# A change to a kernel

A Trainium2 kernel in raw Bass. Each change is traced through the code before it is run; then its result is given, and at the end why.

## The inputs

From the reference program:

~~~python
kernel_name = 'mk_adj_ffn_d1_adj_r2_495cfe'
_drawn_inputs = setup_inputs
def setup_inputs(seed: int=0):
    np.random.seed(seed)
    _w = jnp.asarray
    def _rec_inputs():
        import jax
        import jax.numpy as jnp
        _gk = jax.random.key(seed)
        x = 4.136e-05 + 0.9999 * jax.random.normal(jax.random.fold_in(_gk, 1), (2048, 256), jnp.float32)
        _a = jax.random.bernoulli(jax.random.fold_in(_gk, 2), 0.00195312, (2048, 2048))
        _a = jnp.logical_or(_a, jnp.swapaxes(_a, -1, -2))
        _af = _a.astype(jnp.float32)
        adj = _af
        return (x, adj)
    x, adj = _rec_inputs()
    def _L0_gnn_setup():
        import jax, jax.numpy as jnp
        import numpy as np
        N = 8192
        D_IN = 256
        D_OUT = 256
        AVG_DEG = 32.0
        key = jax.random.key(seed)
        k1, k2, k3, k4 = jax.random.split(key, 4)
        p = AVG_DEG / N
        adjacency = (jax.random.uniform(k1, (N, N)) < p).astype(jnp.float32)
        adjacency = jnp.maximum(adjacency, adjacency.T)
        node_degree = jnp.sum(adjacency, axis=1, keepdims=True) + 1.0
        x = jax.random.normal(k2, (N, D_IN), dtype=jnp.float32)
        W = jax.random.normal(k3, (D_IN, D_OUT), dtype=jnp.float32) * (1.0 / np.sqrt(D_IN))
        b = jax.random.normal(k4, (D_OUT,), dtype=jnp.float32) * 0.01
        return {'x': x, 'adjacency': adjacency, 'node_degree': node_degree, 'W': W, 'b': b}
    _L0_gnn_all = _L0_gnn_setup()
    _L0_gnn_in = {k: v for k, v in _L0_gnn_all.items() if k in ('W', 'b')}
    del _L0_gnn_all
    def _L0_ffn_setup():
        import jax, jax.numpy as jnp
        import numpy as np
        E = 8
        K = 1
        D = 256
        I = 1024
        B, T = (2, 1024)
        key = jax.random.key(seed)
        ks = jax.random.split(key, 7)
        s = 0.02
        x = jax.random.normal(ks[0], (B, T, D), jnp.float32)
        gate_w = jax.random.normal(ks[1], (E, D), jnp.float32) * s
        w1 = jax.random.normal(ks[2], (E, I, D), jnp.float32) * s
        w2 = jax.random.normal(ks[3], (E, D, I), jnp.float32) * s
        w3 = jax.random.normal(ks[4], (E, I, D), jnp.float32) * s
        sw1 = jax.random.normal(ks[5], (I, D), jnp.float32) * s
        sw2 = jax.random.normal(ks[6], (D, I), jnp.float32) * s
        return {'x': x, 'gate_w': gate_w, 'w1': w1, 'w2': w2, 'w3': w3, 'sw1': sw1, 'sw2': sw2}
    _L0_ffn_all = _L0_ffn_setup()
    _L0_ffn_in = {k: v for k, v in _L0_ffn_all.items() if k in ('gate_w', 'w1', 'w2', 'w3', 'sw1', 'sw2')}
    del _L0_ffn_all
    return {'x': x, 'adj': adj, 'L0_gnn_W': _L0_gnn_in['W'], 'L0_gnn_b': _L0_gnn_in['b'], 'L0_ffn_gate_w': _L0_ffn_in['gate_w'], 'L0_ffn_w1': _L0_ffn_in['w1'], 'L0_ffn_w2': _L0_ffn_in['w2'], 'L0_ffn_w3': _L0_ffn_in['w3'], 'L0_ffn_sw1': _L0_ffn_in['sw1'], 'L0_ffn_sw2': _L0_ffn_in['sw2']}
def setup_inputs(seed=0):
    import zlib
    import numpy as np
    out = dict(_drawn_inputs(seed))
    spreads = {}
    factors = {'L0_gnn_b': 8.0}
    for name, (base, spread) in spreads.items():
        noise = np.random.default_rng([zlib.crc32(name.encode()), seed]).standard_normal(out[name].shape)
        drawn = base * np.exp(spread * noise) if base else spread * noise
        out[name] = jnp.asarray(drawn.astype(out[name].dtype))
    for name, factor in factors.items():
        out[name] = (out[name] * factor).astype(out[name].dtype)
    return out
~~~

## The kernel

This version passes the check below. Parts that the changes do not touch are left out, as marked.

~~~python
from contextlib import ExitStack
import math
import concourse.bass as bass
from concourse import mybir
F32 = mybir.dt.float32
F32R = mybir.dt.float32r
BF16 = mybir.dt.bfloat16
I32 = mybir.dt.int32
U32 = mybir.dt.uint32
ALU = mybir.AluOpType
ACT = mybir.ActivationFunctionType
AX_X = mybir.AxisListType.X
P = 128
BANK = 512
EPS = 1e-5
def gnn_moe(nc, x_in, adj_t, w_in, b_in, gate_t, experts, sw1_t, sw2_t, out):
    N, D = out.shape
    E = gate_t.shape[1]
    I = sw1_t.shape[1]
    NT = N // P
    KD = D // P
    NI = I // P
    QT = BANK // P
    NQ = NT // QT
    CJ = 2
    NC = NT // CJ
    RAW = 4
    TURN = NT - 4
    AR = 4
    LEAD = 2 * AR
    HALF = 2 * P
    NB = 2 * NQ * NI
    STEPS = NT + E - 1
    WCOL = experts.shape[2]
    W2AT = 2 * KD * I
    EC = 12
    ECW = WCOL // EC
    ER = 4
    EP = [0, W2AT // 4, W2AT, WCOL]
    EUP = W2AT // ECW
    IH = I // BANK
    assert KD == 2 and IH == 2 and NT == NQ * QT and RAW % 2 == 0 and NC % RAW == 0
    ROW = D + 2
    REGION = N + P
    SPARE = E * REGION
    sorted_x = nc.dram_tensor("sorted_x", (SPARE + P, ROW), F32, kind="Internal").ap()
    XR = 4
# ... lines 48 to 50 left out
    def place(name, shape, dtype, at=None):
        n = size[dtype]
        for k in shape[1:]:
            n *= k
        n = (n + 31) // 32 * 32
        where = top if at is None else at
        t = nc.alloc_sbuf_tensor_at(name, shape, dtype, offset=where[0])
        where[0] += n
        assert where[0] <= nc.sbuf_usable_end, (name, where[0])
        return t
# ... lines 61 to 69 left out
    gel_hi = place("gel_hi", [P, 2, HALF], F32R)
    gel_lo = place("gel_lo", [P, 2, HALF], F32R)
# ... lines 72 to 78 left out
    before = place("before", [P, P], BF16)
# ... lines 80 to 156 left out
    LAST = (NQ - 2) * 2 * NI
    EARLY_RANKS_AT, THIRD_RANKS_AT, XF_AT, GATE_AT, RANKS_AT = 9, 9, 8, 11, 14
    DVE_AT = 26
    EARLY, MORE = 4, 8
    FIRST_AT, FIRST_ROWS = EC + 1, 3
    FILLS_AT = 2 * EC - ER
    STORE_FROM = 3 * EC + ER
    with ExitStack() as ctx:
        bank = [ctx.enter_context(nc.psum_tensor(f"bank{i}", [P, BANK], F32)) for i in range(8)]
        def acc(q, it):
            return bank[(4 if q % 2 else 0) + it]
        def other(q):
            return 0 if q % 2 else 4
        def xf_bank(q, b):
            return bank[other(q + 1) + b]
        def gate_bank(q):
            return bank[4 if q == NQ - 1 else other(q + 1) + 2]
        def logit_in(q):
            return bank[(4, 0, 7, 5)[q]][:, 0:QT * 2 * E]
        def rank_in(q, first, n):
            at = QT * 2 * E + first
            return bank[(4, 0, 7, 5)[q]][:, at:at + n]
        def degree_in(q):
            return bank[other(q) + (3 if q > 0 else 1)][:, 0:QT]
        def up_bank(m):
            stage = min(m // (2 * NI), NQ - 2)
            return bank[(4 if m >= (2 * NQ - 1) * NI else other(stage + 1)) + m % 2]
        def shared_bank(hq, k):
            if hq % 2:
                return acc(min(hq // 2 + 1, NQ - 1), 2 + k)
            return bank[other(min(hq // 2, NQ - 2) + 1) + 2 + k]
        def sem(name):
            return ctx.enter_context(nc.semaphore(name))
        x_first = sem("x_first")
        x_loaded = [sem(f"x_loaded{g}") for g in range(NQ)]
        bias_loaded = sem("bias_loaded")
        w_loaded = sem("w_loaded")
        shared_loaded = sem("shared_loaded")
        gate_loaded = sem("gate_loaded")
        adj_loaded = [sem(f"adj_loaded{r}") for r in range(RAW)]
        consts = sem("consts")
        pool_self = sem("pool_self")
        dve_consts = sem("dve_consts")
        split_hi = sem("split_hi")
        split_lo = sem("split_lo")
        sw_hi_ok = sem("sw_hi_ok")
        sw_lo_ok = sem("sw_lo_ok")
        dve_self = sem("dve_self")
        var_ready = sem("var_ready")
# ... lines 206 to 224 left out
        agg_free = sem("agg_free")
# ... lines 226 to 232 left out
        sh_ps = sem("sh_ps")
        sh_gelu = sem("sh_gelu")
        sh_hi = sem("sh_hi")
        sh_lo = sem("sh_lo")
        sh_used = sem("sh_used")
# ... lines 238 to 240 left out
        rank_read = sem("rank_read")
# ... lines 242 to 270 left out
        def hi_part(s):
            return a_hi[:, s, :] if s < AR else a_hi_more[:, s - AR, :]
        def lo_part(s):
            return a_lo[:, s, :] if s < AR else a_lo_more[:, s - AR, :]
        def ring(q):
            return AR if q < 2 else LEAD
        def slot_used(q, j):
            n = q * NT + j
            return n - AR + 1 if q < 2 or (q == 2 and j < AR) else n - LEAD + 1
        def two_tiles(xfT, q, b):
            return xfT[:, q % 2, :, b * HALF:(b + 1) * HALF].rearrange("p k (t n) -> p t k n", t=2)
        def raw_at(e, c):
            slot = c % ER if isinstance(e, int) and e < 2 else c
            return slot, eraw[:, slot, :] if slot < ER else eraw_more[:, slot - ER, :]
        def raws_loaded(e, c):
            if isinstance(e, int) and e < 2:
                return (e * (EC // ER) + (c // ER + 1)) * 16
            return e * 16 + ((2 * (EC // ER) - 1) * 16 if c < ER else -16)
        def shared_piece(i, sw1, sw2):
            if i < 4:
                return sw1[:, i // 2, (i % 2) * BANK:(i % 2 + 1) * BANK]
            return sw2[:, 2 * (i - 4):2 * (i - 3)]
        def piece_bank(i):
            at = bank[(2, 3, 0, 1, 2, 3, 2, 3)[i]][:, :]
            return at if i < 4 else at.rearrange("p (a n) -> p a n", a=2)
        def xsT_in(s):
            if isinstance(s, int) and s == 0:
                return bank[1][:, 0:D]
            if isinstance(s, int) and s == 1:
                return bank[5][:, HALF:HALF + D]
            return bank[7][:, 0:D]
        block = ctx.enter_context(nc.Block())
        @block.sync
        def _(sp):
            def rows_of_x(first, last, loaded):
                sp.dma_start(resid[:, first:last, :], x_in[:, first:last, :]).then_inc(loaded, 16)
            def chunk(q, c, n):
                if n is not None:
                    sp.wait_ge(adj_lo_ok, (n - RAW + 1) * CJ)
                    sp.wait_ge(adj_counted, (n - RAW + 1) * CJ)
                src = adj_t[c * CJ * P:(c + 1) * CJ * P, bass.ds(q * BANK, BANK)]
                sp.dma_start(araw[:, c % RAW, :, :], src.rearrange("(j p) i -> p j i", p=P)
                             ).then_inc(adj_loaded[c % RAW], 16)
# ... lines 314 to 323 left out
            def rows_of_out(first, last):
                sp.dma_start(out[first * P:last * P, :].rearrange("(t p) d -> p t d", p=P), resid[:, first:last, :]
                             ).then_inc(x2_stored, 16)
            sp.wait_ge(sh_free, NT // 2)
            rows_of_out(0, NT // 2)
            for e in range(E):
                for c in range(EC):
# ... lines 331 to 337 left out
                    if e == 2 and c == ER:
                        sp.wait_ge(sh_used, NB)
                    if e > 2:
                        sp.wait_ge(elo_ok, n - EC + 1)
# ... lines 342 to 359 left out
        def _(pool):
            selfs = [0]
            def then_wait(ins):
                selfs[0] += 1
                ins.then_inc(pool_self, 1)
                pool.wait_ge(pool_self, selfs[0])
# ... lines 366 to 387 left out
            pool.iota(step_at[:], pattern=[[P, STEPS]], base=0, channel_multiplier=0,
                      allow_small_or_imprecise_dtypes=True).then_inc(consts, 1)
            def adj_lows(q, first, last):
                for j in range(first, last):
                    adj_low(j % (RAW * CJ), q * NT + j, j % ring(q))
            def adj_low(u, n, s):
                pool.wait_ge(adj_hi_ok, n + 1)
                pool.tensor_tensor(lo_part(s), araw[:, u // CJ, u % CJ, :],
                                   hi_part(s).bitcast(F32), ALU.subtract).then_inc(adj_lo_ok, 1)
            def first_lows():
                for t in range(NT):
                    adj_low(t % (RAW * CJ), t, t % AR)
            def shared_lows(first, n):
                if n == 0:
                    return
                def one(u, m):
                    pool.wait_ge(sh_hi, m + 1)
                    pool.tensor_tensor(gel_lo[:, u, :], gel[:, u, :], gel_hi[:, u, :].bitcast(F32),
                                       ALU.subtract).then_inc(sh_lo, 1)
                if n <= 2:
                    for m in range(first, first + n):
                        one(m % 2, m)
                else:
                    with pool.Fori(0, n // 2) as m:
                        for u in range(2):
                            one(u, m * 2 + (first + u))
            def expert_high(e, slot, h, loaded=ehi_loaded):
                src = experts[bass.ds(e, 1), :, :].rearrange("a p n -> (a p) n")
                pool.dma_start(ering[:, slot, 0, EP[h]:EP[h + 1]], src[:, EP[h]:EP[h + 1]]
                               ).then_inc(loaded[h], 16)
            def end_of(e):
                return pool.value_load(end_i[0:1, bass.ds(e, 1)], min_val=1, max_val=STEPS + 1)
            def low(e, slot, c, first=False):
                if c * ECW in EP:
                    h = EP.index(c * ECW)
                    if first:
                        pool.wait_ge(ehi_first[h], 16)
                    else:
                        pool.wait_ge(ehi_loaded[h], e * 16)
                raw_slot, raw = raw_at(e, c)
                pool.wait_ge(eraw_loaded[raw_slot], raws_loaded(e, c))
                pool.tensor_tensor(ering[:, slot, 1, c * ECW:(c + 1) * ECW], raw,
                                   ering[:, slot, 0, c * ECW:(c + 1) * ECW].bitcast(F32),
                                   ALU.subtract).then_inc(elo_ok, 1)
            def expert(e, slot, last=None, ahead=None, next_at=EC - 3):
                for c in range(EC):
# ... lines 434 to 445 left out
                        expert_high(e + 1, 1 - slot, 0)
                        expert_high(e + 1, 1 - slot, 1)
                        if static:
                            continue
                    low(e, slot, c)
            def exp_of_z(q):
                pool.wait_ge(z_top_ok, q + 1)
                pool.tensor_tensor(weight[:, 2, :], e_base[:], weight[:, 0, :], ALU.pow).then_inc(exp_ok, 1)
            def scatter(q, first, last):
                pool.wait_ge(pos_ok, q + 1)
                for t in range(q * QT + first, q * QT + last):
                    pool.indirect_dma_start(out=sorted_x,
                                            out_offset=bass.IndirectOffsetOnAxis(ap=pos[:, t:t + 1], axis=0),
                                            in_=rows[:, t, :], in_offset=None).then_inc(scattered, 16)
            first_lows()
            adj_lows(1, 0, AR)
            for q in range(1, NQ):
                adj_lows(q, ring(q), NT)
                if q >= 2:
                    scatter(q - 2, 0, QT)
                if q < NQ - 1:
                    for j in range(LEAD):
                        shared_lows((q - 1) * 2 * NI + 2 * j, 2)
                        if j < AR - 1:
                            adj_lows(q + 1, j, j + 1)
                        elif j == AR - 1:
                            exp_of_z(q - 1)
                        else:
                            adj_lows(q + 1, j - 1, j)
                    adj_lows(q + 1, LEAD - 1, LEAD)
            shared_lows(LAST, 2)
            pool.wait_ge(agg_sum, NQ)
            pool.wait_ge(adj_counted, NQ * NT)
            expert_high(0, 0, 0, ehi_first)
            shared_lows(LAST + 2, 1)
            expert_high(0, 0, 1, ehi_first)
            shared_lows(LAST + 3, 2)
            pool.wait_ge(var_eps, 1)
            pool.tensor_tensor(rstd[:], std[:], minus_half[:], ALU.pow).then_inc(last_rstd, 1)
            shared_lows(LAST + 5, 1)
            expert_high(0, 0, 2, ehi_first)
            shared_lows(LAST + 6, 1)
            pool.wait_ge(agg_free, NQ * QT)
            expert_high(1, 1, 0)
            shared_lows(LAST + 7, 1)
            exp_of_z(NQ - 2)
            shared_lows(LAST + 8, 2)
            expert_high(1, 1, 1)
            shared_lows(LAST + 10, 1)
            scatter(2, 0, 1)
            shared_lows(LAST + 11, 1)
# ... lines 497 to 532 left out
        def _(act):
            act.dma_start(w_raw[:], w_in.rearrange("(k p) n -> p k n", p=P)).then_inc(w_loaded, 16)
            def load_table(function):
                act.activation(table_use[:], eps[:], function)
            def stds(k, first=0, last=QT):
                act.wait_ge(var_ready, QT * k + last)
                act.activation(std[:, first:last], mv[:, first:last, 1], ACT.Sqrt, bias=eps[:, 0:1]
                               ).then_inc(std_ready, 1)
            def scaled_rows(t, k):
                act.wait_ge(scale_ready, k)
                act.activation(norm[:, t, :], resid[:, t, :], ACT.Identity, bias=shift[:, t % QT:t % QT + 1],
                               scale=rstd[:, t % QT:t % QT + 1]).then_inc(ln_ready, 1)
            def xn_high(t):
                act.wait_ge(xnT_ps, t + 1)
                if t >= 2:
                    act.wait_ge(z_ps, t - 1)
                act.activation(xnT_hi[:, t % 2], bank[4 + t % 2][:, 0:D].rearrange("p (k n) -> p k n", k=KD),
                               ACT.Copy).then_inc(xnT_hi_ok, 1)
            def z_high(t):
                act.wait_ge(z_ps, t + 1)
                act.activation(zz[:, t, 0, :], bank[6 + t % 2][:, 0:D], ACT.Copy).then_inc(z_hi_ok, 1)
                if t >= QT:
                    act.activation(norm[:, t, :], bank[6 + t % 2][:, 0:D], ACT.Copy).then_inc(z_copied, 1)
            def adj_high(u, loads, used, s):
                act.wait_ge(adj_loaded[u // CJ], loads * 16)
                if used is not None:
                    act.wait_ge(agg_tile, used)
                act.activation(hi_part(s), araw[:, u // CJ, u % CJ, :], ACT.Copy).then_inc(adj_hi_ok, 1)
            act.wait_ge(dve_consts, 1)
            load_table(ACT.Sqrt)
            stds(0, 0, 1)
            act.wait_ge(w_loaded, 16)
            act.activation(w_hi[:], w_raw[:], ACT.Copy).then_inc(split_hi, 1)
            act.dma_start(bias[:], b_in.rearrange("(a d) -> a d", a=1).partition_broadcast(P)
                          ).then_inc(bias_loaded, 16)
            xn_high(0)
            stds(0, 1, QT)
            act.wait_ge(consts, 1)
            act.activation(ident_r[:], ident[:], ACT.Copy).then_inc(split_hi, 1)
            xn_high(1)
            LATER = (6, 9)
# ... lines 574 to 584 left out
                if QT <= t + 3 < NT:
                    scaled_rows(t + 3, (t + 3) // QT)
                if t == LATER[0]:
                    act.dma_start(gate_raw[:], gate_t.rearrange("(k p) n -> p k n", p=P)).then_inc(gate_loaded, 16)
                    act.dma_start(sw1_raw[:], sw1_t.rearrange("(k p) n -> p k n", p=P)).then_inc(shared_loaded, 16)
                elif t == LATER[1]:
                    act.dma_start(sw2_raw[:], sw2_t.rearrange("(k p) n -> p k n", p=P)).then_inc(shared_loaded, 16)
            def adj_highs(q, first, last):
                for j in range(first, last):
                    n = q * NT + j
                    adj_high(n % (RAW * CJ), n // (RAW * CJ) + 1, slot_used(q, j), j % ring(q))
            def copy_sums(q):
                act.wait_ge(agg_sum, q + 1)
                for it in range(QT):
                    act.activation(agg[:, it, :], acc(q, it)[:, 0:D], ACT.Copy).then_inc(agg_copied, 1)
            def xfT_highs(q):
                for b in range(2):
                    act.wait_ge(xfT_ps, 2 * q + b + 1)
                    act.activation(two_tiles(xfT_hi, q, b),
                                   xf_bank(q, b)[:, :].rearrange("p (t k n) -> p t k n", t=2, k=KD),
                                   ACT.Copy).then_inc(xfT_hi_ok, 1)
            def shared_blocks(first, n):
                def one(u, m, early):
                    act.wait_ge(sh_ps, m + 1)
                    if not early:
                        act.wait_ge(sh_lo, m - 1)
                    act.activation(gel[:, u, :], up_bank(first + u)[:, 0:HALF], ACT.Gelu).then_inc(sh_gelu, 1)
                    act.wait_ge(sh_gelu, m + 1)
                    if not early:
                        act.wait_ge(sh_used, m - 1)
                    act.activation(gel_hi[:, u, :], gel[:, u, :], ACT.Copy).then_inc(sh_hi, 1)
                skip = 2 if first == 0 else 0
                for m in range(skip):
                    one(m, m, True)
                if n - skip == 2:
                    for u in range(2):
                        one(u, first + skip + u, False)
                elif n > skip:
                    with act.Fori(0, (n - skip) // 2) as m:
                        for u in range(2):
                            one(u, m * 2 + (first + skip + u), False)
            def split_gate():
                act.wait_ge(gate_loaded, 16)
                act.activation(gate_r[:, :, 0:E], gate_raw[:], ACT.Copy).then_inc(split_hi, 1)
            def shared_piece_high(i):
                if i == 0:
                    act.wait_ge(shared_loaded, 32)
                    act.wait_ge(agg_free, QT)
                if i >= 4:
                    act.wait_ge(sw_lo_ok, i - (3 if i < 6 else 1))
                raw = shared_piece(i, sw1_raw, sw2_raw)
                act.activation(piece_bank(i), raw, ACT.Copy)
                act.activation(shared_piece(i, sw1_hi, sw2_r[:, :, 0, :]), raw, ACT.Copy).then_inc(sw_hi_ok, 1)
            adj_highs(1, 0, AR)
            copy_sums(0)
            for q in range(1, NQ):
                if q == 1:
                    split_gate()
                if q > 1:
                    stds(NQ + q - 1)
                for j in range(ring(q), NT - 1 if q == 1 else NT):
                    adj_highs(q, j, j + 1)
                    if q == 1 and AR + 2 <= j < AR + 10:
                        shared_piece_high(j - AR - 2)
                    if q == 1 and j == AR + 3:
                        stds(NQ + q - 1)
                    if AR + 4 <= j < AR + 6 and q == 1 or LEAD + 1 <= j < LEAD + 3 and q > 1:
                        for i in range(2):
                            scaled_rows((q - 1) * QT + 2 * (j - (AR + 4 if q == 1 else LEAD + 1)) + i, NQ + q - 1)
                xfT_highs(q - 1)
                if q == 1:
                    adj_highs(q, NT - 1, NT)
                load_table(ACT.Gelu)
                copy_sums(q)
                if q == 1:
                    act.wait_ge(consts, 2)
                    act.dma_start(sorted_x[SPARE:SPARE + P, :], pad_row[:]).then_inc(filled, 16)
                if q < NQ - 1:
                    for j in range(LEAD):
                        shared_blocks((q - 1) * 2 * NI + 2 * j, 2)
                        adj_highs(q + 1, j, j + 1)
            shared_blocks(LAST, XF_AT)
            xfT_highs(NQ - 1)
            shared_blocks(LAST + XF_AT, 3 * NI - XF_AT)
            shared_blocks(LAST + 3 * NI, NI - 2)
            def load_rows(s, u):
                row = act.value_load(step_row[0:1, bass.ds(s, 1)], min_val=0, max_val=SPARE)
                act.dma_start(xs[:, u, :], sorted_x[bass.ds(row, P), :]).then_inc(xs_loaded[u], 16)
            def rows_high(n):
                act.wait_ge(xsT_ps, n)
                act.activation(xsT_hi[:], xsT_in(n - 1).rearrange("p (k n) -> p k n", k=KD), ACT.Copy
                               ).then_inc(xsT_hi_ok, 1)
            def silus(s):
                for h in range(IH):
                    act.wait_ge(up_ps, s * IH + (h + 1))
                    act.activation(sil[:, h * BANK:(h + 1) * BANK], bank[h][:, :], ACT.Silu).then_inc(silu_ok, 1)
            def y_copy(s):
                act.wait_ge(steps_done, s + 2)
                act.activation(y_rows[:, bass.ds(s, 1), :].rearrange("p a d -> p (a d)"), bank[6][:, 0:D],
                               ACT.Copy).then_inc(y_copied, 1)
            def hid_highs(s):
                for h in range(IH):
                    act.wait_ge(hidT_ps, s * IH + (h + 1))
                    act.activation(hidT_hi[:, h * 4:(h + 1) * 4, :],
                                   bank[4 + h][:, :].rearrange("p (k n) -> p k n", n=P), ACT.Copy
                                   ).then_inc(hidT_hi_ok, 1)
            def step(s, u):
                if not isinstance(s, int) or s + 2 < STEPS:
                    act.wait_ge(hid_ok, (s - 1) * IH)
                    load_rows(s + 2, (u + 2) % XR)
                silus(s)
                if not isinstance(s, int) or s + 1 < STEPS:
                    rows_high(s + 2)
                y_copy(s - 1)
                hid_highs(s)
# ... lines 700 to 714 left out
        def _(dve):
            selfs = [0]
            def chained(ins):
                selfs[0] += 1
                ins.then_inc(dve_self, 1)
            def settle():
                dve.wait_ge(dve_self, selfs[0])
# ... lines 722 to 724 left out
            def statistics(tiles_of, first, last):
                for i in range(first, last):
                    chained(dve.bn_stats(stats[:, i, :], resid[:, tiles_of[i], :]))
            def aggregates(first=0, last=QT):
                settle()
                for i in range(first, last):
                    dve.bn_aggr(mv[:, i, :], stats[:, i, :]).then_inc(var_ready, 1)
            def variances(tiles_of):
                statistics(tiles_of, 0, QT)
                aggregates()
            def normalize(k, tiles_of, first=0, last=QT):
                dve.wait_ge(std_ready, k + 2 if k > 0 else 1 if first == 0 else 2)
                chained(dve.reciprocal(rstd[:, first:last], std[:, first:last]))
                settle()
                rows_of(tiles_of, first, last)
            def rows_of(tiles_of, first, last):
                for i, t in list(enumerate(tiles_of))[first:last]:
                    dve.tensor_scalar(norm[:, t, :], resid[:, t, :], mv[:, i, 0:1], rstd[:, i:i + 1],
                                      ALU.subtract, ALU.mult).then_inc(ln_ready, 1)
            def scales(k):
                dve.wait_ge(std_ready, k + 2)
                dve.wait_ge(ln_ready, k * QT)
                chained(dve.reciprocal(rstd[:], std[:]))
                settle()
                dve.scalar_tensor_tensor(shift[:], mv[:, :, 0], -1.0, rstd[:], ALU.mult, ALU.mult
                                         ).then_inc(scale_ready, 1)
            def group(q):
                return range(q * QT, (q + 1) * QT)
            def xn_low(t):
                dve.wait_ge(xnT_hi_ok, t + 1)
                dve.tensor_tensor(xnT_lo[:, t % 2], bank[4 + t % 2][:, 0:D].rearrange("p (k n) -> p k n", k=KD),
                                  xnT_hi[:, t % 2].bitcast(F32), ALU.subtract).then_inc(xnT_lo_ok, 1)
            def z_low(t):
                dve.wait_ge(z_hi_ok, t + 1)
                if t >= QT:
                    dve.wait_ge(z_copied, t + 1 - QT)
                dve.tensor_tensor(zz[:, t, 1, :], bank[6 + t % 2][:, 0:D], zz[:, t, 0, :].bitcast(F32),
                                  ALU.subtract).then_inc(z_ok, 1)
            def z_and_bias(t):
                if t == 0:
                    dve.wait_ge(bias_loaded, 16)
                dve.tensor_tensor(norm[:, t, :], bank[6 + t % 2][:, 0:D], bias[:], ALU.add).then_inc(bias_added, 1)
            def add_bias(q):
                dve.wait_ge(z_copied, q * QT)
                for t in group(q):
                    dve.tensor_tensor(norm[:, t, :], norm[:, t, :], bias[:], ALU.add).then_inc(bias_added, 1)
            def count_chunk(q, r, loads, n, first):
                dve.wait_ge(adj_loaded[r], loads * 16)
                into = count[:, q % 2, :, :]
                if first:
                    dve.tensor_scalar(into, araw[:, r, :, :], 0.0, None, ALU.not_equal).then_inc(adj_counted, CJ)
                else:
                    dve.wait_ge(adj_counted, n * CJ)
                    dve.scalar_tensor_tensor(into, araw[:, r, :, :], 0.0, into, ALU.not_equal, ALU.add
                                             ).then_inc(adj_counted, CJ)
# ... lines 780 to 784 left out
            dve.wait_ge(split_hi, 1)
            dve.tensor_tensor(w_lo[:], w_raw[:], w_hi[:].bitcast(F32), ALU.subtract).then_inc(split_lo, 1)
            dve.wait_ge(x_loaded[0], 16)
            statistics(group(0), 1, 2)
# ... lines 789 to 818 left out
            def split_gate():
                dve.wait_ge(split_hi, 3)
                dve.tensor_tensor(gate_r[:, :, E:2 * E], gate_raw[:], gate_r[:, :, 0:E].bitcast(F32),
                                  ALU.subtract).then_inc(split_lo, 1)
            def shared_pieces(first, last):
                for i in range(first, last):
                    dve.wait_ge(sw_hi_ok, i + 1)
                    dve.tensor_tensor(shared_piece(i, sw1_lo, sw2_r[:, :, 1, :]), piece_bank(i),
                                      shared_piece(i, sw1_hi, sw2_r[:, :, 0, :]).bitcast(F32),
                                      ALU.subtract).then_inc(sw_lo_ok, 1)
            def count_chunks(q, first, last):
                for c in range(first, last):
                    n = q * NC + c
                    count_chunk(q, c % RAW, n // RAW + 1, n, c == 0)
            def inverse_degree(q):
                dve.wait_ge(deg_ps, q + 1)
                chained(dve.tensor_scalar(deg[:], degree_in(q), 1.0, None, ALU.max))
                settle()
                dve.reciprocal(dinv2[:], deg[:]).then_inc(dinv_ok, 1)
            def first_products(q):
                dve.wait_ge(dinv_ok, q + 1)
                dve.wait_ge(bias_added, (q + 1) * QT)
                for it, t in enumerate(group(q)):
                    dve.wait_ge(agg_copied, q * QT + it + 1)
                    low = acc(q, it)[:, D:2 * D]
                    chained(dve.scalar_tensor_tensor(low, low, dinv2[:, it:it + 1], norm[:, t, :], ALU.mult, ALU.add))
            def finish_gnn(q):
                settle()
                for it in range(QT):
                    low = acc(q, it)[:, D:2 * D]
                    chained(dve.scalar_tensor_tensor(low, agg[:, it, :], dinv2[:, it:it + 1], low,
                                                     ALU.mult, ALU.add))
                settle()
                for it, t in enumerate(group(q)):
                    dve.scalar_tensor_tensor(resid[:, t, :], acc(q, it)[:, D:2 * D], 0.0, resid[:, t, :],
                                             ALU.max, ALU.add).then_inc(agg_free, 1)
                dve.wait_ge(agg_free, (q + 1) * QT)
            def xfT_lows(q):
                for b in range(2):
                    dve.wait_ge(xfT_hi_ok, 2 * q + b + 1)
                    dve.tensor_tensor(two_tiles(xfT_lo, q, b),
                                      xf_bank(q, b)[:, :].rearrange("p (t k n) -> p t k n", t=2, k=KD),
                                      two_tiles(xfT_hi, q, b).bitcast(F32),
                                      ALU.subtract).then_inc(xfT_lo_ok, 1)
            def copy_gate(q):
                dve.wait_ge(gate_ps, q + 1)
                dve.tensor_copy(gate_out[0:2 * E, :], gate_bank(q)[0:2 * E, :]).then_inc(gate_copied, 1)
            def logits(q):
                def part(w):
                    return logit_in(q).rearrange("p (t n) -> p t n", t=QT)[:, :, w * E:(w + 1) * E]
                at = logit[:, q * QT:(q + 1) * QT, :]
                dve.wait_ge(logit_ps, q + 1)
                chained(dve.tensor_copy(at, part(1)))
                settle()
                dve.tensor_tensor(at, part(0), at, ALU.add).then_inc(logit_ok, 1)
            def first_sums(hq):
                dve.wait_ge(sh_used, (hq + 1) * NI)
                for k in range(2):
                    chained(dve.tensor_tensor(resid[:, hq * 2 + k, :], shared_bank(hq, k)[:, 0:D],
                                              resid[:, hq * 2 + k, :], ALU.add))
            def second_sums(hq):
                settle()
                for k in range(2):
                    dve.tensor_tensor(resid[:, hq * 2 + k, :], shared_bank(hq, k)[:, D:2 * D],
                                      resid[:, hq * 2 + k, :], ALU.add).then_inc(sh_free, 1)
            def add_shared(hq):
                first_sums(hq)
                second_sums(hq)
            def step(ins):
                chained(ins)
                settle()
            def over_e(ap):
                return ap.rearrange("p (t a) -> p t a", a=1).to_broadcast([P, QT, E])
            def per_e(ap, n):
                return ap.rearrange("p (a e) -> p a e", a=1).to_broadcast([P, n, E])
            def choose(q):
                at = logit[:, q * QT:(q + 1) * QT, :]
                less = e_less[:, 0:QT, :]
                dve.wait_ge(logit_ok, q + 1)
                step(dve.tensor_reduce(top1[:], at, AX_X, ALU.max))
                step(dve.tensor_tensor(hot[:], at, over_e(top1[:]), ALU.is_equal))
                step(dve.tensor_tensor(r_a[:], hot[:], less, ALU.mult))
                step(dve.tensor_reduce(choice[:], r_a[:], AX_X, ALU.min))
                step(dve.tensor_tensor(hot[:], less, over_e(choice[:]), ALU.is_equal))
                dve.tensor_copy(hot_b[:, q * QT:(q + 1) * QT, :], hot[:]).then_inc(hot_ok, 1)
                dve.tensor_tensor(weight[:, 0, :], top1[:], top1[:], ALU.subtract).then_inc(z_top_ok, 1)
            def read_ranks(q):
                dve.wait_ge(rank_ps, q + 1)
                step(dve.tensor_tensor(r_a[:], rank_in(q, 0, QT * E).rearrange("p (t e) -> p t e", e=E),
                                       per_e(rank_base[:], QT), ALU.add))
                dve.tensor_tensor(rank_base[:], rank_in(q, QT * E, E), rank_base[:], ALU.add).then_inc(rank_read, 1)
            def place_rows(q):
                dve.wait_ge(rank_read, q + 1)
                step(dve.tensor_tensor(r_a[:], r_a[:], hot[:], ALU.mult))
                chained(dve.tensor_reduce(pos_f[:], r_a[:], AX_X, ALU.add))
                dve.wait_ge(exp_ok, q + 1)
                step(dve.reciprocal(weight[:, 1, :], weight[:, 2, :]))
                step(dve.tensor_tensor(rows[:, q * QT:(q + 1) * QT, D + 1], weight[:, 1, :], weight[:, 2, :], ALU.mult))
                dve.tensor_copy(pos[:, q * QT:(q + 1) * QT], pos_f[:]).then_inc(pos_ok, 1)
# ... lines 918 to 922 left out
            for q in range(1, NQ):
# ... lines 924 to 941 left out
                if q == 1:
                    shared_pieces(7, 8)
                    split_gate()
                xfT_lows(q - 1)
                if q == 1:
                    add_bias(q)
                count_chunks(q, NC - 2, NC)
                copy_gate(q - 1)
                inverse_degree(q)
                first_products(q)
                finish_gnn(q)
                if q == NQ - 1:
                    dve.wait_ge(ln_ready, NT + q * QT)
                    variances(group(q))
                    dve.wait_ge(var_ready, 2 * NT)
                    dve.tensor_scalar(std[:], mv[:, :, 1], EPS, None, ALU.add).then_inc(var_eps, 1)
                    dve.wait_ge(last_rstd, 1)
                    rows_of(group(q), 0, QT)
                logits(q - 1)
                if q < NQ - 1:
                    choose(q - 1)
                    read_ranks(q - 1)
                    place_rows(q - 1)
                    add_shared(2 * (q - 1))
                    dve.wait_ge(sh_lo, q * 2 * NI)
                    count_chunks(q + 1, 0, 3)
                    add_shared(2 * (q - 1) + 1)
            choose(NQ - 2)
            read_ranks(NQ - 2)
            xfT_lows(NQ - 1)
            place_rows(NQ - 2)
            def low_chunk(c):
                if c * ECW in EP:
                    dve.wait_ge(ehi_first[EP.index(c * ECW)], 16)
                dve.wait_ge(eraw_loaded[c % ER], (c // ER + 1) * 16)
                dve.tensor_tensor(ering[:, 0, 1, c * ECW:(c + 1) * ECW], eraw[:, c % ER, :],
                                  ering[:, 0, 0, c * ECW:(c + 1) * ECW].bitcast(F32),
                                  ALU.subtract).then_inc(elo_ok, 1)
            low_chunk(0)
            copy_gate(NQ - 1)
            low_chunk(1)
            logits(NQ - 1)
            choose(NQ - 1)
            add_shared(2 * (NQ - 2))
            read_ranks(NQ - 1)
            for c in range(2, EARLY):
# ... lines 988 to 1013 left out
            def rows_low(n, u):
                dve.wait_ge(xsT_hi_ok, n)
                dve.tensor_tensor(xsT_lo[:], xsT_in(n - 1).rearrange("p (k n) -> p k n", k=KD),
                                  xsT_hi[:].bitcast(F32), ALU.subtract).then_inc(xsT_lo_ok, 1)
                dve.tensor_copy(row_token[:, bass.ds(n - 1, 1)], xs[:, u, D:D + 1]).then_inc(token_ok, 1)
            dve.wait_ge(sh_lo, LAST + DVE_AT)
            for m in range(LAST + DVE_AT, NB):
                if m == NB - 2:
                    rows_low(1, 0)
                dve.wait_ge(sh_hi, m + 1)
                dve.tensor_tensor(gel_lo[:, m % 2, :], gel[:, m % 2, :], gel_hi[:, m % 2, :].bitcast(F32),
                                  ALU.subtract).then_inc(sh_lo, 1)
                if m == LAST + DVE_AT:
                    first_sums(2 * NQ - 2)
                if m == LAST + DVE_AT + 1:
                    second_sums(2 * NQ - 2)
            def hids(s, u):
                for h in range(IH):
                    dve.wait_ge(silu_ok, s * IH + (h + 1))
                    dve.scalar_tensor_tensor(hid[:, h * BANK:(h + 1) * BANK], bank[2 + h][:, :],
                                             xs[:, u, D + 1:D + 2],
                                             sil[:, h * BANK:(h + 1) * BANK], ALU.mult, ALU.mult
                                             ).then_inc(hid_ok, 1)
            def hid_lows(s):
                for h in range(IH):
                    dve.wait_ge(hidT_hi_ok, s * IH + (h + 1))
                    dve.tensor_tensor(hidT_lo[:, h * 4:(h + 1) * 4, :],
                                      bank[4 + h][:, :].rearrange("p (k n) -> p k n", n=P),
                                      hidT_hi[:, h * 4:(h + 1) * 4, :].bitcast(F32), ALU.subtract
                                      ).then_inc(hidT_lo_ok, 1)
            def y_add(s):
                dve.wait_ge(y_copied, s + 1)
                y = y_rows[:, bass.ds(s, 1), :].rearrange("p a d -> p (a d)")
                dve.tensor_tensor(y, bank[6][:, D:2 * D], y, ALU.add).then_inc(y_ok, 1)
# ... lines 1048 to 1051 left out
            def one_step(s, u, more):
                hids(s, u)
                if more:
                    rows_low(s + 2, (u + 1) % XR)
                y_add(s - 1)
                hid_lows(s)
# ... lines 1058 to 1064 left out
        def _(pe):
            def transposes(into, source):
                for k in range(KD):
                    ins = pe.transpose(into[:, k * P:(k + 1) * P], source[:, k * P:(k + 1) * P], ident[:])
                return ins
            def keep_clock_up(n):
                for _ in range(n):
                    pe.transpose(bank[0][:, 0:P], ident[:], ident[:])
            def xn_transpose(t):
                pe.wait_ge(ln_ready, t + 1)
                if t >= 2:
                    pe.wait_ge(xnT_lo_ok, t - 1)
                transposes(bank[4 + t % 2], norm[:, t, :]).then_inc(xnT_ps, 1)
# ... lines 1078 to 1092 left out
            def agg_part(q, j, s, n, first=False):
                pe.wait_ge(adj_lo_ok, n + 1)
                zt = zz[:, bass.ds(j, 1), :, :].rearrange("p a h d -> p (a h d)")
                for it in range(QT):
                    if first and q == 1 and it == 1:
                        pe.wait_ge(dinv_ok, 1)
                    if first and q >= 2 and it == 0:
                        pe.wait_ge(agg_free, (q - 1) * QT)
                    if first and q >= 2 and it == 2:
                        pe.wait_ge(sh_free, (2 * (q - 2) + 1) * 2)
# ... lines 1103 to 1107 left out
            def agg_end(q):
                for it in range(QT):
                    ins = pe.matmul(acc(q, it)[:, :], ident_r[:], zz[:, q * QT + it, :, :].rearrange("p h d -> p (h d)"),
                                    start=False, stop=True)
                ins.then_inc(agg_sum, 1)
            def degrees(q):
                pe.wait_ge(adj_counted, (q + 1) * NT)
                for it in range(QT):
                    for j in range(CJ):
                        ins = pe.matmul(degree_in(q)[:, it:it + 1], count[:, q % 2, j, it * P:(it + 1) * P],
                                        ones[:, 0:1], start=j == 0, stop=j == CJ - 1)
                ins.then_inc(deg_ps, 1)
# ... lines 1120 to 1145 left out
            def agg_quarter(q):
                for j in range(NT):
                    if j == TURN:
                        xf_transposes(q - 1)
                    agg_part(q, j, j % ring(q), q * NT + j, j == 0)
                agg_end(q)
            def xf_transposes(q):
                pe.wait_ge(agg_free, (q + 1) * QT)
                if q == 0:
                    pe.wait_ge(sw_lo_ok, 4)
                elif q < NQ - 1:
                    pe.wait_ge(pos_ok, q)
                for it in range(QT):
                    t = q * QT + it
                    pe.wait_ge(ln_ready, NT + t + 1)
                    ins = transposes(xf_bank(q, it // 2)[:, (it % 2) * D:(it % 2 + 1) * D], norm[:, t, :])
                    if it % 2:
                        ins.then_inc(xfT_ps, 1)
            def gate(q):
                if 0 < q < NQ - 1:
                    pe.wait_ge(sh_free, 2 * q * 2)
                pe.wait_ge(xfT_lo_ok, 2 * q + 2)
                n = 0
                for k in range(KD):
                    for a in (xfT_hi, xfT_lo):
                        ins = pe.matmul(gate_bank(q)[0:2 * E, :], gate_r[:, k, :], a[:, q % 2, k, :],
                                        start=n == 0, stop=n == 2 * KD - 1)
                        n += 1
                ins.then_inc(gate_ps, 1)
            def gate_back(q):
                pe.wait_ge(gate_copied, q + 1)
                pe.wait_ge(agg_free, min(q + 2, NQ) * QT)
                for it in range(QT):
                    ins = pe.transpose(logit_in(q)[:, it * 2 * E:(it + 1) * 2 * E],
                                       gate_out[0:2 * E, it * P:(it + 1) * P], ident[0:2 * E, 0:2 * E])
                ins.then_inc(logit_ps, 1)
            def shared_up(m):
                hq, ib = m // NI, m % NI
                q, half = hq // 2, hq % 2
                if m >= 2:
                    pe.wait_ge(sh_gelu, m - 1)
                if m == (2 * NQ - 1) * NI:
                    pe.wait_ge(pos_ok, NQ)
                n = 0
                for k in range(KD):
                    for w, a in ((sw1_hi, xfT_hi), (sw1_hi, xfT_lo), (sw1_lo, xfT_hi)):
# ... lines 1192 to 1194 left out
                        n += 1
                ins.then_inc(sh_ps, 1)
            def shared_down(m):
                hq, ib = m // NI, m % NI
                if ib == 0 and hq % 2:
                    pe.wait_ge(agg_free, QT * min(hq // 2 + 2, NQ))
                    pe.wait_ge(rank_read, min(hq // 2 + 1, NQ - 1))
                    if hq == 2 * NQ - 1:
                        pe.wait_ge(sh_free, (hq - 1) * 2)
                elif ib == 0:
                    pe.wait_ge(gate_copied, min(hq // 2 + 1, NQ - 1))
                    pe.wait_ge(dinv_ok, min(hq // 2 + 2, NQ))
                    if hq > 0:
                        pe.wait_ge(sh_free, (hq if hq < 2 * (NQ - 1) else hq - 1) * 2)
                pe.wait_ge(sh_lo, m + 1)
                for k in range(2):
                    pe.matmul(shared_bank(hq, k)[:, :], gel_hi[:, m % 2, k * P:(k + 1) * P],
                              sw2_r[:, ib, :, :].rearrange("p h d -> p (h d)"), start=ib == 0, stop=False)
                    ins = pe.matmul(shared_bank(hq, k)[:, 0:D], gel_lo[:, m % 2, k * P:(k + 1) * P],
                                    sw2_r[:, ib, 0, :], start=False, stop=ib == NI - 1)
                ins.then_inc(sh_used, 1)
            def shared(first, n, between={}, to_end=True):
                for m in range(first, first + n + (2 if to_end else 0)):
                    if m - first in between:
                        between[m - first]()
                    if m < first + n:
                        shared_up(m)
                    if m >= first + 2:
                        shared_down(m - 2)
            def ranks(q):
                pe.wait_ge(hot_ok, q + 1)
                for it in range(QT):
                    into = rank_in(q, it * E, E)
                    pe.matmul(into, before[:], hot_b[:, q * QT + it, :], start=True, stop=it == 0)
                    for t in range(it):
                        pe.matmul(into, ones[:], hot_b[:, q * QT + t, :], start=False, stop=t == it - 1)
                for t in range(QT):
                    ins = pe.matmul(rank_in(q, QT * E, E), ones[:], hot_b[:, q * QT + t, :],
                                    start=t == 0, stop=t == QT - 1)
                ins.then_inc(rank_ps, 1)
            def rows_transpose(s, u, loads):
                pe.wait_ge(xs_loaded[u], loads * 16)
                transposes(xsT_in(s), xs[:, u, 0:D]).then_inc(xsT_ps, 1)
# ... lines 1238 to 1267 left out
            def hid_transposes(s):
                for h in range(IH):
                    pe.wait_ge(hid_ok, s * IH + (h + 1))
                    if h == 1 and isinstance(s, int) and s == 0:
                        pe.wait_ge(xsT_lo_ok, 2)
                    for k in range(NI // IH):
                        ins = pe.transpose(bank[4 + h][:, k * P:(k + 1) * P],
                                           hid[:, h * BANK + k * P:h * BANK + (k + 1) * P], ident[:])
                    ins.then_inc(hidT_ps, 1)
            def down(s):
# ... lines 1278 to 1282 left out
                for k in range(NI):
                    if k % (NI // IH) == 0:
                        pe.wait_ge(hidT_lo_ok, s * IH + (k // (NI // IH) + 1))
                    w2 = ering[:, bass.ds(slot, 1), :, W2AT + k * D:W2AT + (k + 1) * D].rearrange("p a h n -> p (a h) n")
                    pe.matmul(bank[6][:, :], hidT_hi[:, k, :], w2, start=k == 0, stop=False)
# ... lines 1288 to 1300 left out
            def one_step(s, u, loads):
                up(s)
                if u == 1:
                    pe.wait_ge(sh_free, 2 * 2 * NQ)
                if loads is not None:
                    rows_transpose(s + 1, (u + 1) % XR, loads)
                else:
                    pe.transpose(bank[7][:, 0:P], ident[:], ident[:]).then_inc(xsT_ps, 1)
                down(s - 1)
                hid_transposes(s)
# ... lines 1311 to 1316 left out
def kernel(x, adj, L0_gnn_W, L0_gnn_b, L0_ffn_gate_w, L0_ffn_w1, L0_ffn_w2, L0_ffn_w3, L0_ffn_sw1, L0_ffn_sw2):
# ... lines 1318 to 1320 left out
    def by_rows(w):
        e, r, n = w.shape
        return w.reshape(e, r // P, P, n).transpose(0, 2, 1, 3).reshape(e, P, -1)
# ... lines 1324 to 1338 left out
    args = [nc.dram_tensor(k, v.shape, mybir.dt.from_np(v.dtype), kind="ExternalInput").ap()
            for k, v in arrays.items()]
    out = nc.dram_tensor("out", np.asarray(x).shape, F32, kind="ExternalOutput").ap()
# ... lines 1342 to 1345 left out
~~~

## The check

Each version is built for the chip and then run in the instruction-level simulator with its race detector on. The run must end, and the outputs must be finite and agree with the reference within bounds. A version can fail by a data race, a semaphore race, a deadlock, NaN or inf, wrong values, a read of memory that it has not written, or a refusal by the build. The simulator fills memory that was never written with NaN and refuses most reads of bytes that still belong to an earlier tile.

## Change 1, to the kernel above

~~~diff
--- before.py
+++ after.py
@@ -181,6 +181,8 @@
         def up_bank(m):
             stage = min(m // (2 * NI), NQ - 2)
             return bank[(4 if m >= (2 * NQ - 1) * NI else other(stage + 1)) + m % 2]
+        def gel_in(m):
+            return up_bank(m)[:, HALF:2 * HALF]
         def shared_bank(hq, k):
             if hq % 2:
                 return acc(min(hq // 2 + 1, NQ - 1), 2 + k)
@@ -464,15 +466,14 @@
                 if q >= 2:
                     scatter(q - 2, 0, QT)
                 if q < NQ - 1:
-                    for j in range(LEAD):
+                    pool.wait_ge(sh_lo, (q - 1) * 2 * NI)
+                    for j in range(AR):
                         shared_lows((q - 1) * 2 * NI + 2 * j, 2)
                         if j < AR - 1:
                             adj_lows(q + 1, j, j + 1)
-                        elif j == AR - 1:
-                            exp_of_z(q - 1)
-                        else:
-                            adj_lows(q + 1, j - 1, j)
-                    adj_lows(q + 1, LEAD - 1, LEAD)
+                    exp_of_z(q - 1)
+                    adj_lows(q + 1, AR - 1, LEAD)
+            pool.wait_ge(sh_lo, LAST)
             shared_lows(LAST, 2)
             pool.wait_ge(agg_sum, NQ)
             pool.wait_ge(adj_counted, NQ * NT)
@@ -603,6 +604,14 @@
                     act.activation(two_tiles(xfT_hi, q, b),
                                    xf_bank(q, b)[:, :].rearrange("p (t k n) -> p t k n", t=2, k=KD),
                                    ACT.Copy).then_inc(xfT_hi_ok, 1)
+            def shared_blocks_in_psum(first, n):
+                for m in range(first, first + n):
+                    act.wait_ge(sh_ps, m + 1)
+                    act.wait_ge(sh_lo, m - 1)
+                    act.activation(gel_in(m), up_bank(m)[:, 0:HALF], ACT.Gelu).then_inc(sh_gelu, 1)
+                    act.wait_ge(sh_gelu, m + 1)
+                    act.wait_ge(sh_used, m - 1)
+                    act.activation(gel_hi[:, m % 2, :], gel_in(m), ACT.Copy).then_inc(sh_hi, 1)
             def shared_blocks(first, n):
                 def one(u, m, early):
                     act.wait_ge(sh_ps, m + 1)
@@ -661,7 +670,10 @@
                     act.dma_start(sorted_x[SPARE:SPARE + P, :], pad_row[:]).then_inc(filled, 16)
                 if q < NQ - 1:
                     for j in range(LEAD):
-                        shared_blocks((q - 1) * 2 * NI + 2 * j, 2)
+                        if j < AR:
+                            shared_blocks((q - 1) * 2 * NI + 2 * j, 2)
+                        else:
+                            shared_blocks_in_psum((q - 1) * 2 * NI + 2 * j, 2)
                         adj_highs(q + 1, j, j + 1)
             shared_blocks(LAST, XF_AT)
             xfT_highs(NQ - 1)
@@ -871,6 +883,11 @@
                 chained(dve.tensor_copy(at, part(1)))
                 settle()
                 dve.tensor_tensor(at, part(0), at, ALU.add).then_inc(logit_ok, 1)
+            def shared_lows_from_psum(first, n):
+                for m in range(first, first + n):
+                    dve.wait_ge(sh_hi, m + 1)
+                    dve.tensor_tensor(gel_lo[:, m % 2, :], gel_in(m), gel_hi[:, m % 2, :].bitcast(F32),
+                                      ALU.subtract).then_inc(sh_lo, 1)
             def first_sums(hq):
                 dve.wait_ge(sh_used, (hq + 1) * NI)
                 for k in range(2):
@@ -960,10 +977,17 @@
                 logits(q - 1)
                 if q < NQ - 1:
                     choose(q - 1)
+                    second_half = (2 * q - 1) * NI
+                    dve.wait_ge(sh_lo, second_half)
+                    shared_lows_from_psum(second_half, 1)
                     read_ranks(q - 1)
+                    shared_lows_from_psum(second_half + 1, 1)
                     place_rows(q - 1)
-                    add_shared(2 * (q - 1))
-                    dve.wait_ge(sh_lo, q * 2 * NI)
+                    shared_lows_from_psum(second_half + 2, 1)
+                    first_sums(2 * (q - 1))
+                    shared_lows_from_psum(second_half + 3, 1)
+                    second_sums(2 * (q - 1))
+                    shared_lows_from_psum(second_half + 4, NI - 4)
                     count_chunks(q + 1, 0, 3)
                     add_shared(2 * (q - 1) + 1)
             choose(NQ - 2)
~~~

### Trace

1. Hunks in order.
 - `gel_in(m)`: new view, columns 256:512 of `up_bank(m)`.
 - Pool loop: lows only for `j < AR` (8 per stage), new `pool.wait_ge(sh_lo, (q - 1) * 2 * NI)`, `exp_of_z` and `adj_lows` regrouped, and a wait for `LAST` after the loop.
 - ACT: `shared_blocks_in_psum` has Gelu write PSUM `gel_in(m)`, then copies it to `gel_hi`.
 - ACT loop: `j >= AR` uses the new function.
 - DVE: `shared_lows_from_psum` reads `gel_in(m)` and writes `gel_lo`, incrementing `sh_lo`.
 - DVE stage loop: those lows are interleaved with `read_ranks`, `place_rows` and the sums; the wait for `q * 2 * NI` goes.

2. Sizes. NT = 16, NI = 8, NQ = 4, QT = 4, LAST = 32. The new path runs for q = 1 (m = 8..15) and q = 2 (m = 24..31). For m = 8..15, stage is 0 and `other(1)` is 0, so `up_bank` is bank 0 for even m and bank 1 for odd m. For m = 24..31, `other(2)` is 4: banks 4 and 5. Blocks m and m + 2 share one bank.

3. Are the operands legal? Banks are F32, so the Gelu output to PSUM is a 4-byte write, and the page on PSUM allows ScalarE such writes. The DVE subtraction takes one PSUM input (`gel_in`) and one SBUF input (`gel_hi`), within the limit of one PSUM tensor input. Pool never sees `gel_in`: its lows keep reading `gel` for m = 0..7, which `shared_blocks` still writes. 256 fp32 columns from 256 end exactly at 512.

4. Does `sh_lo` keep its meaning with two incrementing engines? Stage q = 1: Pool raises it to 8; DVE waits for `second_half = (2 * 1 - 1) * 8 = 8`, then raises it to 16. Pool waits for 16 before m = 16. Stage q = 2: Pool to 24, DVE waits for 24 and goes to 32, and Pool waits for `LAST` = 32. Each handover is fenced, so no count is reachable by two different increments.

5. Can the new order deadlock? DVE low(8) needs `sh_hi` 9; copy(8) needs `sh_used` 7, from `shared_down(6)`. The ranks matmuls appear to go between blocks (`EARLY_RANKS_AT` is 9; the call is left out). At offset 9, up(8) and down(6) are already issued, so low(8) can finish before `read_ranks(0)`. `shared_down(8)` waits for `rank_read` 1, supplied by that read before low(9). `place_rows` waits for `exp_ok` 1: Pool issues `exp_of_z(0)` after lows 0..7, and `z_top_ok` came from `choose(0)`. `first_sums(0)` needs `sh_used` 8, from down(7), which needs only Pool's low(7). The later lows 12..15 follow the up, Gelu, copy, low cycle. No cycle is visible here.

6. Do the regrouped `adj_lows` starve anyone? `adj_lows(2, 3, 8)` now follows `exp_of_z`. ACT's `adj_highs(2, j, j + 1)` for j = 4..7 use slots 4..7 under `slot_used` with LEAD, so they need no low of this stage first. Chunks 0..3 of q = 2 need counts up to (19 - 4 + 1) * 2 = 32, all from q = 1. That closes.

7. Are `gel_hi` and `gel_lo` safe? Copy(m) waits `sh_used >= m - 1`, so down(m - 2) has finished with both halves of slot m % 2, and low(m) waits `sh_hi >= m + 1`. Gelu(m) overwrites `gel_in` only after `sh_lo >= m - 1`, meaning low(m - 2) has read it. Data in columns 256:512 is thus ordered by address.

8. What of the bank holding `gel_in(m)`? PE also writes this bank. `shared_up` has `if m >= 2: pe.wait_ge(sh_gelu, m - 1)`; its matmul lines are left out, but ACT reads their result at `up_bank(m)[:, 0:HALF]`. Take m = 10: the wait is `sh_gelu >= 9`, satisfied once Gelu(8) ends. Formerly that was the last access to bank 0 for block 8, since `gel` was in SBUF. Now two accesses follow Gelu(8): ACT's copy of `gel_in(8)` and DVE's low(8), both reading bank 0, columns 256:512.

9. Does PE's program order cover it? In `shared`, trip m issues `shared_up(m)` and then `shared_down(m - 2)`. Before up(10) comes down(7), which waits `sh_lo >= 8`, only low(7). The wait that would cover low(8) is in down(8), `sh_lo >= 9`, issued after up(10). So up(10) may begin as soon as `sh_gelu` is 9. Copy(8) starts on that same count, `act.wait_ge(sh_gelu, m + 1)` = 9, plus `sh_used >= 7`, which down(6) already gave. Low(8) on DVE comes still later, on `sh_hi` 9.

10. Does another wait of PE intervene? `ranks(0)` waits `hot_ok`, which DVE raises in `choose`, before low(8). Down(7), hq = 0 with ib = 7, has only its `sh_lo` wait among the printed lines. A middle trip repeats it: up(12) waits `sh_gelu` 11, while copy(10) and low(10) read bank 0 afterwards. In stage q = 2, up(26) against copy(24) and low(24) does so in bank 4. For the last pair of stage one, m = 14 and 15, the following writes to banks 0 and 1 come after downs that wait `sh_lo` 16, so that end is fenced.

11. Do disjoint columns excuse it? The Trainium skill's page on PSUM states that a TensorE write and a ScalarE or VectorE access to the same bank and quadrant at once collide even at disjoint columns; it tells authors to guard by bank, not address. The outputs span all 128 partitions, so every quadrant is shared. The kernel elsewhere orders such pairs: `z_low` waits `z_copied` so that ACT's and DVE's reads of one bank do not overlap.

12. Weighing. Semaphore handovers, deadlock, operand rules and address-level hazards close. The bank hazard does not: up(m + 2) is released by Gelu(m), while copy(m) and low(m) still read the other half of that bank, with no wait between. It first arises at m = 8 in bank 0, with copy(8) and up(10) released by the same count, so overlap is likely on nearly any schedule. The forecast is a PSUM bank conflict, reported as a data race.

Verdict before the run: it fails with a data race (chance of passing: 8 in 100).

### Result

The version failed with a data race.

~~~text
PsumBankConflict: PSUM bank conflict (core 0): Activation READ(bank0) and the earlier PE WRITE(bank0) both use PSUM bank 0, partitions 0-31, and nothing orders them: the earlier instruction is PE instruction #567 and engine Activation is only synchronized with PE instructions through #541.
Prior Instruction I-3929 :  PE Matmult out=[dt.float32@bank0_set:[[512, 128], [1, 256]]] in=[dt.float32r@xfT_lo_52_set+256:[[2048, 128], [1, 256]], dt.float32r@sw1_hi_109_set+256:[[2048, 128], [1, 128]]] start_tensor_calc=False stop_tensor_calc=False tile_size=(128, 128) tile_position=(0, 0) 
Current Instruction I-1683 : ACT Activation wait:S[sh_used]>=7 out=[dt.float32r@gel_hi_55_set:[[512, 128], [1, 256]]] in=[dt.float32@bank0_set+256:[[512, 128], [1, 256]], 0, 1, 0] func=ActivationFunctionType.Copy  update:S[sh_hi]++1
~~~

## Trying a fix

Step 9 found this: ACT's read behind `S[sh_used]>=7` is copy(8) of `bank0_set+256`, and PE #567, with `sw1_hi` at +256, is up(10). `shared_up` must wait for `sh_lo` m - 1, which also covers copy(m - 2), wherever block m - 2 uses `gel_in`.

~~~diff
--- before.py
+++ after.py
@@ -1209,4 +1209,6 @@
                 if m >= 2:
                     pe.wait_ge(sh_gelu, m - 1)
+                    if m - 2 < LAST and (m - 2) // NI % 2:
+                        pe.wait_ge(sh_lo, m - 1)
                 if m == (2 * NQ - 1) * NI:
                     pe.wait_ge(pos_ok, NQ)
~~~

Low(m - 2) is the last reader of the bank and follows copy(m - 2), so the wait orders both before up(m), in both stages. A new cycle looks unlikely: down(m - 2) already waits for the same count right after up(m), and low(m - 2) needs nothing from up(m). The left-out PE schedule and later code that the first stop never reached remain the risk. Chance of passing: 85 in 100.

The patched version passed the check.

The run confirms that up(m) after low(m - 2) clears the conflict and closes no cycle of waits; the patched version was not run on a chip. It cures the fault for the reads by blocks 8 to 13 and 24 to 29 alike and keeps the change whole. The overlap of up(m) with copy(m - 2) and low(m - 2) is given up. At m = 16, 17, 32 and 33 the wait is not needed, since `up_bank(m)` changes banks there.

## Why change 1 failed

The deciding rule, from the Trainium skill's page on PSUM: two engines may not use one bank and quadrant at once, disjoint columns included. The page says the chip raises `PSUM_COLLISION` and colliding reads are mostly wrong, so an overlap on a chip can give an error and wrong data. Before the change Gelu wrote `gel` in SBUF and was the bank's last access, so `sh_gelu` sufficed.

The trace in hindsight. The forecast was right. Steps 8 and 9 decided it, and step 11 supplied the rule that makes disjoint columns no defence. Step 5 rested partly on a guess about where the ranks matmuls are issued, and the end of step 10 on PE's later order, part of which is left out. The failing run settles the pair at m = 8; the later pairs, up(12) with copy(10) and up(26) with copy(24), and the DVE reads by low(m), were not run to a report. The wait in the patched version covers all of these pairs, and its run passed.

To carry over. When an intermediate moves into the spare columns of a PSUM bank, list every later access by ScalarE and VectorE and check that the wait releasing the next TensorE write to the same quadrants of that bank comes after the last of them, not after the access that used to be last. ScalarE and VectorE accesses there need the same order between themselves.
